# A change to a kernel

A Trainium2 kernel in raw Bass. Each change is traced through the code before it is run; then its result is given, and at the end why.

## The inputs

From the reference program:

~~~python
kernel_name = 'mk_conv_preact_d2_conv_nchw512_r2_324dd7'
~~~

The reference program's inputs, by name, type and shape:

~~~text
x: float32 [4, 256, 32, 32]
L0_conv_h_qkv_w: float32 [256, 384]
L0_conv_h_proj_w: float32 [128, 128]
L0_conv_h_proj_b: float32 [128]
L0_conv_l_q_w: float32 [256, 128]
L0_conv_l_kv_w: float32 [256, 256]
L0_conv_l_proj_w: float32 [128, 128]
L0_conv_l_proj_b: float32 [128]
L1_conv_weight: float32 [256, 256, 3, 3]
L1_conv_bias: float32 [256]
L1_conv_mask_weight: float32 [256]
L1_conv_filter: float32 [256, 1]
~~~

## The kernel

This version passes the check below. Parts that the changes do not touch are left out, as marked.

~~~python
from contextlib import ExitStack
import concourse.bass as bass
from concourse import mybir
F32 = mybir.dt.float32
F32R = mybir.dt.float32r
I32 = mybir.dt.int32
ALU = mybir.AluOpType
ACT = mybir.ActivationFunctionType
AX_X = mybir.AxisListType.X
P = 128
B, C, H, W = 4, 256, 32, 32
KT = C // P
HW = H * W
WS = 2
NW = WS * WS
HG, WG = H // WS, W // WS
G = HG * WG
HALF = 512
HEADS, HD = 4, 32
SCALE = HD ** -0.5
MT = G // P
LT = HEADS * MT
SC = 3 * HD
SM = SC + 2
NB = HW // P
TAPS = 9
POS = 4
ROWS = 3
WT = W // 2
RING = 3
GROUP = 8
EPS = 1e-5
ROUND = 12582912.0
MAGIC = 0x5F3759DF
IX_SUM = float(W * H * (H + 1) // 2)
LIN = 2.0 / (H - 1)
C_ID, C_GRP, C_HEAD, C_ONE = 0, P, 2 * P, 2 * P + HD
C_IX = C_ONE + HD
C_POS = C_IX + H
C_ALL = C_POS + H
SEL_COLS = NW * P
WQ, WK, WV, WLQ, WLK, WLV = (P * i for i in range(6))
WCOLS = 6 * P
LA_SLOT = (0, 1, 2, 0, 1, 2, 0, 1)
ST_SLOT = (0, 1, 0, 1, 1, 0, 2, 1)
PB_SLOT = (0, 1, 0, 2)
V_SUM, V_DIFF, V_LEFT, V_RIGHT = range(POS)
EVENTS = KT * POS
POS_MM = KT * ROWS * 3
OUT_MM = POS * POS_MM
CONV_MM = KT * OUT_MM
ROW_ORDER = ((0, -1, 1), (-1, 1, 0))
RAW_TAPS = TAPS * C
EARLY = 8
REST = (4, 3, 5, 3, 4, 8)
FRONT = (0, 0, 0, 0, 8, 5, 5, 5, 5, 5, 6, 10, 23)
WARM = (5, 0, 0, 0, 0, 0, 6, 1, 2, 4, 4)
N_GN, N_MASK, N_SOFT, N_POOL, N_BLOCKS, N_FOLD = 20, 17, 7, 4, 3, 4
GN_SENT, SOFT_READ = 4, 2
def wait_count(eng, sem, n):
    if not (isinstance(n, int) and n <= 0):
        eng.wait_ge(sem, n)
class Chain:
    def __init__(self, eng, sem, length, image):
        self.eng, self.sem, self.base, self.length, self.n = eng, sem, image * length, length, 0
    def __call__(self, ins):
        self.n += 1
        ins.then_inc(self.sem, 1)
        if self.n < self.length:
            self.eng.wait_ge(self.sem, self.base + self.n)
def build(nc, x, wqkv, whp, wlp, bh, bl, cw, cb, mw, filt, consts, selectors, out):
    with ExitStack() as ctx:
        def sb(name, shape, dt=F32):
            return ctx.enter_context(nc.sbuf_tensor(name, shape, dt))
        def sem(name):
            return ctx.enter_context(nc.semaphore(name))
# ... lines 77 to 87 left out
        xn = sb("xn", [P, KT, HW])
        p_w = sb("p_w", [P, HW], F32R)
        pool_hi, pool_lo = [p_w[:, i * KT * G:(i + 1) * KT * G].rearrange("p (k g) -> p k g", k=KT) for i in range(2)]
        q_w = sb("q_w", [P, HW])
        k_w = sb("k_w", [P, HW])
        v_w = sb("v_w", [P, HW])
        qs = sb("qs", [P, HEADS, HW], F32R)
        ks = sb("ks", [P, HEADS, G], F32R)
        lv = sb("lv", [P, MT, P])
        probs_at = nc.sbuf_base
        probs = sb("probs", [P, LT, HW])
        qk = probs[:, LT - NW:LT, :]
        xn_hi, xn_lo = [nc.alloc_sbuf_tensor_at(name, [P, KT, HW], F32R, offset=probs_at + (LT - NW + i * KT) * HW * 4)
                        for i, name in enumerate(("xn_hi", "xn_lo"))]
        pv = (q_w[:], k_w[:], xn[:, 0], xn[:, 1])
        lq_hi, lq_lo = probs[:, 0].bitcast(F32R), probs[:, 1]
        lk_hi, lk_lo = probs[:, 2, 0:G].bitcast(F32R), probs[:, 2, G:2 * G]
        lm_hi, lm_lo = probs[0:NB * HEADS, 3, 0:P].bitcast(F32R), probs[0:NB * HEADS, 3, P:2 * P]
        raw = probs[:, 2:4].rearrange("p a b -> p (a b)")
        raw_w = raw[:, 0:KT * WCOLS].rearrange("p (k n) -> p k n", k=KT)
        raw_sel = raw[:, KT * WCOLS:KT * WCOLS + SEL_COLS]
        s_soft = k_w[:].rearrange("p (n j r) -> p n j r", n=NB, j=NW)
        s_exp, s_hi = s_soft[:, :, :, 0:HEADS], s_soft[:, :, :, HEADS:2 * HEADS]
        s_max = sb("s_max", [P, NB, HEADS])
        s_den = sb("s_den", [P, NB, HEADS])
        l_max = sb("l_max", [P, P])
# ... lines 114 to 127 left out
        cps = ctx.enter_context(nc.psum_tensor("cps", [P, 2, HALF], F32))
        slot = [ctx.enter_context(nc.psum_tensor(f"slot{i}", [P, 2, HALF], F32)) for i in range(3)]
# ... lines 130 to 137 left out
        ones = sem("ones")
        gn_c = [sem("gn1_c"), sem("gn2_c")]
        gn_pe = [sem("gn1_pe"), sem("gn2_pe")]
        mask_c, soft_c, pool_c = sem("mask_c"), sem("soft_c"), sem("pool_c")
        xhi_ready, xn_ready = sem("xhi_ready"), sem("xn_ready")
        xlo_ready = sem("xlo_ready")
        proj_pe = sem("proj_pe")
        qkv_sb = sem("qkv_sb")
        lq_act, lq_dve = sem("lq_act"), sem("lq_dve")
        lk_act, lk_dve = sem("lk_act"), sem("lk_dve")
        stacked, max_stacked = sem("stacked"), sem("max_stacked")
        prod_ready = sem("prod_ready")
        ssum_pe, ssum_sb = sem("ssum_pe"), sem("ssum_sb")
        stok_pe, sexp = sem("stok_pe"), sem("sexp")
        pt_pe, pt_act = sem("pt_pe"), sem("pt_act")
        la_pe, la_max = sem("la_pe"), sem("la_max")
        lmt_pe, lm_dve = sem("lmt_pe"), sem("lm_dve")
        pb_pe, pv_ready = sem("pb_pe"), sem("pv_ready")
        pv_pool, pv_dve = sem("pv_pool"), sem("pv_dve")
        st_pe, st_exp = sem("st_pe"), sem("st_exp")
# ... lines 158 to 164 left out
        block = ctx.enter_context(nc.Block())
        def img(b, k, lo=0, n=HW):
            at = (b % RING) * KT * HW + k * HW + lo
            return xy[:, at:at + n]
        def run(step):
            for b in range(B):
                step(b, b == 0, b == B - 1)
        @block.sync
        def _(sp):
            def load(b):
                for k in range(KT):
                    sp.dma_start(img(b, k), x[b, k]).then_inc(x_in[b] if b else x_in[0][k], 16)
            load(0)
            sp.dma_start(cst[:], consts).then_inc(cst_in, 16)
            for c0, src in zip((WQ, WLQ, WLK), wqkv):
                for k in range(KT):
                    sp.dma_start(raw_w[:, k, c0:c0 + src.shape[2]], src[k]).then_inc(w_in, 16)
            for dst, src in ((raw_sel, selectors), (w_out[:, 0], whp), (w_out[:, 1], wlp), (bias[:, 0:1], bh),
                             (bias[:, 1:2], bl), (cbias[:], cb), (mwf[:, 0], mw), (mwf[:, 1], filt)):
                sp.dma_start(dst, src).then_inc(c_in, 16)
            def store(b, o):
                sp.wait_ge(conv_out, b * EVENTS + (o + 1) * POS)
                sp.dma_start(out[b, o], img(b, o)).then_inc(out_done, 16)
            def stack(b):
                def rows(to, part, parts):
                    sp.dma_start(to[HD * part:HD * (part + 1)].bitcast(F32), parts.bitcast(F32)).then_inc(stacked, 16)
                sp.wait_ge(lq_act, b + 1)
                rows(qs, 0, lq_hi)
                rows(qs, 2, lq_hi)
                sp.wait_ge(lq_dve, b + 1)
                rows(qs, 1, lq_lo)
                sp.wait_ge(lk_act, b * 2 + 1)
                rows(ks, 0, lk_hi)
                rows(ks, 1, lk_hi)
                sp.wait_ge(lk_dve, b + 1)
                rows(ks, 2, lk_lo)
            def stack_maxima(b):
                sp.wait_ge(lm_dve, (b + 1) * 2)
                for i, t in enumerate((lm_hi, lm_lo)):
                    sp.dma_start(qs[SC + i:SC + i + 1].bitcast(F32), t.bitcast(F32)).then_inc(max_stacked, 16)
            def step(b, first, last):
                if not first:
                    store(b - 1, 0)
                if not last:
                    stack(b + 1)
                    stack_maxima(b + 1)
                if not first:
                    store(b - 1, 1)
                if b + RING - 1 < B and not first:
                    sp.wait_ge(out_done, b * KT * 16)
                    load(b + RING - 1)
            for k in range(KT):
                sp.dma_start(raw_cw[:, k].rearrange("p r d c -> p (r d c)"), cw[k]).then_inc(cw_in, 16)
            stack(0)
            load(1)
            load(2)
            stack_maxima(0)
            run(step)
            for o in range(KT):
                store(B - 1, o)
            sp.wait_ge(out_done, B * KT * 16)
        CONST_LOADS = 8 * 16
        STACK, MAX_STACK = 6 * 16, 2 * 16
        @block.gpsimd
        def _(pool):
            def mask_sum(b, pooled):
                pool.wait_ge(mask_c, (b + 1) * N_MASK)
                pool.wait_ge(pool_c, pooled * N_POOL)
                for k in range(KT):
                    nc.gpsimd.tensor_tensor(mask[:, k].rearrange("p (h w) -> p h w", h=H),
# ... lines 235 to 237 left out
            def products(b):
                for j in range(NW):
                    nc.gpsimd.tensor_tensor(
                        qk[:, j].rearrange("p (n w) -> p n w", n=NW),
                        q_w[:].rearrange("p (n w) -> p n w", n=NW),
                        k_w[:, j * G:(j + 1) * G].unsqueeze(1).to_broadcast([P, NW, G]),
                        ALU.mult).then_inc(prod_ready, 1)
            def conv_weights(k):
                pool.wait_ge(cw_in, KT * 16)
                taps = raw_cw[:, k].rearrange("p r d c -> p d r c")
                done = k * 10
                def link(ins, wait):
                    ins.then_inc(cw_split, 1)
                    if wait:
                        pool.wait_ge(cw_split, done + wait)
                def high(pos, tap):
                    return nc.gpsimd.tensor_scalar(cw_hi[:, k, pos], taps[:, tap], 1.0, 0.0, ALU.mult, ALU.add)
# ... lines 255 to 267 left out
                link(high(V_DIFF, 0), 10)
                for pos, tap in ((V_SUM, 2), (V_DIFF, 0)):
                    low(pos, tap).then_inc(cw_ready, 1)
            def step(b, first, last):
                pool.wait_ge(proj_pe, b * 5 + 5)
                pool.wait_ge(qkv_sb, b * 3 + 2)
                wait_count(pool, mask_c, b * N_MASK)
                products(b)
                if first:
                    conv_weights(1)
                else:
                    mask_sum(b - 1, b + 1)
                pool.wait_ge(pv_ready, b * NW + 2)
                nc.gpsimd.tensor_tensor(pv[0], pv[0], pv[1], ALU.add).then_inc(pv_pool, 1)
            nc.gpsimd.memset(l_max[:], 0.0).then_inc(zeroed, 1)
            pool.wait_ge(w_split, 1)
            nc.gpsimd.tensor_tensor(w_lo[:], raw_w, w_hi[:].bitcast(F32), ALU.subtract).then_inc(w_split, 1)
            pool.wait_ge(w_split, 2)
            pool.wait_ge(pool_c, N_POOL)
            conv_weights(0)
            run(step)
            mask_sum(B - 1, B)
        @block.scalar
        def _(act):
# ... lines 292 to 298 left out
            def normalise_first():
                act.wait_ge(gn_c[0], N_GN)
                for k in range(KT):
                    scaled(0, k, xn_hi).then_inc(xhi_ready, 1)
            def normalise(b):
                act.wait_ge(gn_c[0], (b + 1) * N_GN)
                act.wait_ge(xlo_ready, b * KT)
                act.wait_ge(pool_c, b * N_POOL)
# ... lines 307 to 310 left out
                for k in range(KT):
                    act.wait_ge(xn_ready, b * KT + k + 1)
                    nc.scalar.copy(xn_hi[:, k], xn[:, k]).then_inc(xhi_ready, 1)
            def projections(b, first):
                wait_count(act, lpv_pe, b)
                act.wait_ge(proj_pe, b * 5 + 1)
                nc.scalar.copy(lq_hi, flat[0]).then_inc(lq_act, 1)
                act.wait_ge(proj_pe, b * 5 + 2)
                nc.scalar.copy(lk_hi, slot[1][:, 0, 0:G]).then_inc(lk_act, 1)
                nc.scalar.activation(lv[:].rearrange("p a b -> p (a b)"), slot[1][:, 1, 0:MT * P], ACT.Copy,
                                     scale=1.0 / NW).then_inc(lk_act, 1)
                wait_count(act, y_ready, b * KT)
                for i, (src, dst) in enumerate(((flat[2], q_w), (flat[0], k_w), (flat_cps if first else flat[1], v_w))):
                    act.wait_ge(proj_pe, b * 5 + i + 3)
                    nc.scalar.copy(dst[:], src).then_inc(qkv_sb, 1)
            def normalise_y(b, normalised):
                act.wait_ge(gn_c[1], (b + 1) * N_GN)
                act.wait_ge(xlo_ready, normalised * KT)
                act.wait_ge(pool_c, normalised * N_POOL)
                for k in range(KT):
                    nc.scalar.activation(xn[:, k], img(b, k), ACT.Identity, bias=gn[1][:, 6, k:k + 1],
                                         scale=gn[1][:, 5, k:k + 1]).then_inc(yn_ready, 1)
            def rectify(b, k):
                act.wait_ge(masked, b * KT + k + 1)
# ... lines 335 to 337 left out
                for k in range(KT):
                    act.wait_ge(v_f32, b * POS + phase * KT + k + 1)
                    nc.scalar.copy(v_hi[:, k, 2 * phase:2 * phase + 2].rearrange("p a b -> p (a b)"),
                                   mask[:, k]).then_inc(v_act, 1)
            def exp_scores(b, tiles):
                for i in tiles:
                    act.wait_ge(st_pe, b * LT + i + 1)
                    nc.scalar.activation(probs[:, i], flat[ST_SLOT[i]], ACT.Exp, scale=SCALE / NW)\
                        .then_inc(st_exp, 1)
            def step(b, first, last):
                if first:
                    act.wait_ge(w_in, 3 * KT * 16)
                    nc.scalar.copy(w_hi[:], raw_w).then_inc(w_split, 1)
                    normalise_first()
                projections(b, first)
                if not first:
                    normalise_y(b - 1, b + 1)
                    rectify(b - 1, 0)
                act.wait_ge(ssum_pe, b + 1)
                nc.scalar.copy(q_w[:], flat_cps if first else flat[0]).then_inc(ssum_sb, 1)
                if not first:
                    rectify(b - 1, 1)
                act.wait_ge(soft_c, b * N_SOFT + SOFT_READ)
                nc.scalar.activation(s_exp, s_exp, ACT.Exp, scale=SCALE).then_inc(sexp, 1)
                if not first:
                    conv_high(b - 1, 0)
                exp_scores(b, range(2))
                if not first:
                    conv_high(b - 1, 1)
                exp_scores(b, range(2, LT - NW))
                act.wait_ge(pt_pe, b + 1)
                nc.scalar.copy(p_w[:], flat[2]).then_inc(pt_act, 1)
                exp_scores(b, range(LT - NW, LT))
                if not last:
                    normalise(b + 1)
# ... lines 373 to 379 left out
        def _(dve):
# ... lines 381 to 424 left out
            def pooling(b):
                link = Chain(dve, pool_c, N_POOL, b)
                link(nc.vector.tensor_tensor(pool_t, xn[:, :, 0:2 * G], xn[:, :, 2 * G:4 * G], ALU.add))
                link(nc.vector.tensor_tensor(pool_s, pool_t[:, :, 0:G], pool_t[:, :, G:2 * G], ALU.add))
                link(nc.vector.tensor_copy(pool_hi[:], pool_s))
                link(nc.vector.tensor_tensor(pool_lo[:], pool_s, pool_hi[:].bitcast(F32), ALU.subtract))
# ... lines 431 to 444 left out
            def mask_parts(b):
                link = Chain(dve, mask_c, N_MASK, b)
                link.n = 1
                dve.wait_ge(mask_c, b * N_MASK + 1)
                g = gn[1]
                both = [t[:].rearrange("p k s n -> p (k s) n") for t in (rc, rw)]
                m4 = mu[:].rearrange("p k s -> p (k s)")
                link(nc.vector.tensor_tensor(both[1], both[0],
                                             cst[:, C_IX:C_IX + H].unsqueeze(1).to_broadcast([P, 2 * KT, H]), ALU.mult))
                link(nc.vector.tensor_reduce(m4, both[1], AX_X, ALU.add))
                link(nc.vector.tensor_tensor(sx[:, 0], mv[1][:, :, 0], g[:, 0], ALU.subtract))
                link(nc.vector.scalar_tensor_tensor(sx[:, 0], sx[:, 0], float(HW), g[:, 5], ALU.mult, ALU.mult))
                link(nc.vector.tensor_scalar(sx[:, 0], sx[:, 0], 1e-9, None, ALU.max))
                link(nc.vector.reciprocal(sx[:, 1], sx[:, 0]))
                link(nc.vector.tensor_tensor(sx[:, 1], sx[:, 1], g[:, 5], ALU.mult))
                link(nc.vector.scalar_tensor_tensor(mu[:], g[:, 0].unsqueeze(2).to_broadcast([P, KT, 2]), -IX_SUM,
                                                    mu[:], ALU.mult, ALU.add))
                link(nc.vector.tensor_tensor(mu[:], mu[:], sx[:, 1].unsqueeze(2).to_broadcast([P, KT, 2]), ALU.mult))
                link(nc.vector.tensor_scalar(m4, m4, 1.0, float(H), ALU.max, ALU.min))
                link(nc.vector.tensor_scalar(m4, m4, ROUND, -ROUND, ALU.add, ALU.add))
                link(nc.vector.tensor_scalar(m4, m4, LIN, -1.0 - LIN, ALU.mult, ALU.add))
                link(nc.vector.tensor_tensor(both[0], cst[:, C_POS:C_POS + H].unsqueeze(1).to_broadcast([P, 2 * KT, H]),
                                             m4.unsqueeze(2).to_broadcast([P, 2 * KT, H]), ALU.subtract))
                link(nc.vector.scalar_tensor_tensor(both[1], both[0], -1.0, both[0], ALU.mult, ALU.max))
                link(nc.vector.tensor_tensor(rw[:].rearrange("p k s n -> p k (s n)"),
                                             rw[:].rearrange("p k s n -> p k (s n)"),
                                             mwf[:, 2].unsqueeze(2).to_broadcast([P, KT, 2 * H]), ALU.mult))
                link(nc.vector.tensor_scalar(rw[:, :, 0], rw[:, :, 0], 1.0, None, ALU.add))
                assert link.n == N_MASK
# ... lines 474 to 494 left out
            def conv_low(b, k, phase):
                dve.wait_ge(v_act, b * POS + phase * KT + k + 1)
                part = slice(2 * phase, 2 * phase + 2)
                nc.vector.tensor_tensor(v_lo[:, k, part].rearrange("p a b -> p (a b)"), mask[:, k],
                                        v_hi[:, k, part].rearrange("p a b -> p (a b)").bitcast(F32),
                                        ALU.subtract).then_inc(v_dve, 1)
            def query_lo(b):
                dve.wait_ge(lq_act, b + 1)
                nc.vector.tensor_tensor(lq_lo, flat[0], lq_hi.bitcast(F32), ALU.subtract).then_inc(lq_dve, 1)
            def key_lo(b):
                dve.wait_ge(lk_act, b * 2 + 2)
                nc.vector.tensor_tensor(lk_lo, slot[1][:, 0, 0:G], lk_hi.bitcast(F32), ALU.subtract).then_inc(lk_dve, 1)
            def maxima(b, blocks):
                for n in blocks:
                    dve.wait_ge(la_pe, b * NB + n + 1)
                    nc.vector.tensor_reduce(l_max[:, bass.ds(n, HEADS, step=NB)],
                                            flat[LA_SLOT[n]].rearrange("p (h m) -> p h m", h=HEADS), AX_X, ALU.max,
                                            negate=True).then_inc(la_max, 1)
            def maxima_parts(b):
                dve.wait_ge(lmt_pe, b + 1)
                rows = slot[2][0:NB * HEADS, 0, 0:P]
                nc.vector.tensor_copy(lm_hi, rows).then_inc(lm_dve, 1)
                dve.wait_ge(lm_dve, b * 2 + 1)
                nc.vector.tensor_tensor(lm_lo, rows, lm_hi.bitcast(F32), ALU.subtract).then_inc(lm_dve, 1)
            def window_softmax(b):
                link = Chain(dve, soft_c, N_SOFT, b)
# ... lines 521 to 553 left out
            def carry():
                nc.vector.memset(idle[:], 0.0)
            def masks(b, meanwhile=lambda: None, afterwards=lambda: None):
                dve.wait_ge(y_ready, (b + 1) * KT)
                carry()
# ... lines 559 to 565 left out
            def front(b, older=None, first=False):
                def older_result(e):
                    if older is not None:
                        conv_result(older, (POS + e,))
                query_lo(b)
                key_lo(b)
                if not first:
                    masks(b - 1)
                    mask_parts(b - 1)
                maxima(b, range(6))
                older_result(V_SUM)
                maxima(b, range(6, NB))
                maxima_parts(b)
                older_result(V_DIFF)
                if not first:
                    for k in range(KT):
                        masked_image(b - 1, k)
                    conv_tiles(b - 1, 0, 0)
                window_softmax(b)
                if not first:
# ... lines 586 to 593 left out
                if not first:
                    for k in range(KT):
                        conv_low(b - 1, k, 1)
            def step(b, first, last):
                late = b + 1 == RING
                stats = Statistics(b + 1, 0)
                def next_statistics():
                    if not last:
                        dve.wait_ge(x_in[b + 1], KT * 16)
                        stats.of_channels()
                if not late:
                    next_statistics()
                for j in range(NW):
                    if j == 2:
                        if not first:
                            conv_result(b - 1, (V_SUM,))
                        if late:
                            next_statistics()
                        if not last:
                            stats.of_groups()
                    dve.wait_ge(pb_pe, b * NW + j + 1)
                    nc.vector.tensor_tensor(
                        pv[j].rearrange("p (n w) -> p n w", n=NW),
                        flat[PB_SLOT[j]].rearrange("p (n w) -> p n w", n=NW),
                        v_w[:, j * G:(j + 1) * G].unsqueeze(1).to_broadcast([P, NW, G]),
                        ALU.mult).then_inc(pv_ready, 1)
                dve.wait_ge(pv_ready, (b + 1) * NW)
                nc.vector.tensor_tensor(pv[2], pv[2], pv[3], ALU.add).then_inc(pv_dve, 1)
                dve.wait_ge(pv_dve, b * 2 + 1)
                dve.wait_ge(pv_pool, b + 1)
                nc.vector.tensor_tensor(q_w[:], pv[0], pv[2], ALU.add).then_inc(pv_dve, 1)
                if not last:
                    stats.scale_and_bias()
                if not first:
                    conv_result(b - 1, (V_DIFF,))
                link = Chain(dve, blocks_c, N_BLOCKS, b)
                blocks = v_w[:].rearrange("p (n c) -> p n c", c=HD)
                inv = s_den[:].rearrange("p n h -> p (n h)")
                for half in range(2):
                    h = slice(half * HALF, (half + 1) * HALF)
                    dve.wait_ge(lden_pe, b * 2 + half + 1)
                    ins = nc.vector.transpose(v_w[:, h], flat[2][:, h])
                link(ins)
                link(nc.vector.reciprocal(inv, blocks[:, :, 0]))
                link(nc.vector.transpose(blocks, inv.unsqueeze(2).to_broadcast([P, HW // HD, HD])))
                residual(b, 0, 1)
                dve.wait_ge(blocks_c, (b + 1) * N_BLOCKS)
                dve.wait_ge(lpv_pe, b + 1)
                nc.vector.tensor_tensor(k_w[:], flat[0], v_w[:], ALU.mult).then_inc(lnorm, 1)
                if not last:
                    split_input(b + 1)
                residual(b, 1, 2)
                if not last:
                    pooling(b + 1)
                if not first:
                    conv_result(b - 1, (V_LEFT, V_RIGHT))
                if last:
                    masks(b, lambda: conv_result(b - 1, (POS + V_SUM,)), lambda: conv_result(b - 1, (POS + V_DIFF,)))
                else:
                    front(b + 1, None if first else b - 1)
# ... lines 654 to 656 left out
            stats.scale_and_bias()
            dve.wait_ge(gn_c[0], N_GN)
            for k in range(KT):
                src = img(0, k).rearrange("p (hg a wg b) -> p a b hg wg", hg=HG, a=WS, wg=WG, b=WS)
                dst = xn[:, k].rearrange("p (a b hg wg) -> p a b hg wg", a=WS, b=WS, hg=HG)
                for a in range(WS):
                    ins = nc.vector.tensor_scalar(dst[:, a], src[:, a], gn[0][:, 5, k:k + 1], gn[0][:, 6, k:k + 1],
                                                  ALU.mult, ALU.add)
                ins.then_inc(xn_ready, 1)
                split_input(0, (k,))
            pooling(0)
            dve.wait_ge(c_in, CONST_LOADS)
            nc.vector.tensor_copy(sel[:].rearrange("p a b -> p (a b)"), raw_sel).then_inc(w_ready, 1)
            nc.vector.memset(ks[SC:SM].bitcast(F32), 1.0).then_inc(ones, 1)
            nc.vector.scalar_tensor_tensor(mwf[:, 2], mwf[:, 1], 1.0, mwf[:, 0], ALU.is_equal,
                                           ALU.mult).then_inc(w_ready, 1)
            dve.wait_ge(w_ready, 2)
            nc.vector.tensor_scalar(mwf[:, 2], mwf[:, 2], -1.0, None, ALU.mult).then_inc(w_ready, 1)
            dve.wait_ge(w_ready, 3)
            front(0, first=True)
# ... lines 677 to 691 left out
        def _(pe):
            def mm(dst, lhsT, rhs, start, stop):
                return nc.tensor.matmul(dst, lhsT, rhs, start=start, stop=stop)
            def split_mm(dst, lhsT, rhs, start=True, stop=True):
                mm(dst, lhsT[0], rhs[0], start, False)
                mm(dst, lhsT[0], rhs[1], False, False)
                return mm(dst, lhsT[1], rhs[0], False, stop)
            def halves(i):
                return slice(i * HALF, (i + 1) * HALF)
            class Convolution:
                def __init__(self, b, at=0):
                    self.b, self.at = b, at
                def more(self, n):
                    b = self.b
                    for i in range(self.at, min(self.at + n, CONV_MM)):
                        o, m = divmod(i, OUT_MM)
                        pos, m = divmod(m, POS_MM)
                        k, m = divmod(m, POS_MM // KT)
                        row, part = divmod(m, 3)
                        dy = ROW_ORDER[k][row]
                        begin, end = m == 0 and k == 0, m == POS_MM // KT - 1 and k == KT - 1
                        if m == 0 and o == 0 and pos in (V_SUM, V_LEFT):
                            pe.wait_ge(v_act, b * POS + pos + k + 1)
                            pe.wait_ge(v_dve, b * POS + pos + k + 1)
                        if begin:
                            wait_count(pe, conv_out, b * EVENTS + o * POS + pos - 1)
                        y0, y1 = max(0, -dy), min(H, H - dy)
                        ins = nc.tensor.matmul(cps[:, pos % 2, y0 * WT:y1 * WT],
                                               (cw_hi, cw_hi, cw_lo)[part][:, k, pos, dy + 1, o * P:(o + 1) * P],
                                               (v_hi, v_lo, v_hi)[part][:, k, pos, (y0 + dy) * WT:(y1 + dy) * WT],
                                               start=begin and pos < 2, stop=end, skip_group_check=pos >= 2)
                        if end:
                            ins.then_inc(conv_pe, 1)
                    self.at += n
            def keep_warm(n):
                for _ in range(n):
                    mm(cps[:, 0, 0:C_ALL], cst[:, C_ID:C_ID + P], cst[:, 0:C_ALL], True, True)
            class NoConvolution:
                at = 0
                def more(self, n):
                    pass
            def group_means(b, i):
                pe.wait_ge(gn_c[i], b * N_GN + GN_SENT)
                mm(slot[2][:, 0, 0:2 * KT], cst[:, C_GRP:C_GRP + P], mv[i][:].rearrange("p k s -> p (k s)"),
                   True, True).then_inc(gn_pe[i], 1)
            def project(to, c0, tile_ready=lambda k: None):
                for k in range(KT):
                    tile_ready(k)
                    for i in range(2):
                        last = split_mm(to[:, i], (w_hi[:, k, c0:c0 + P], w_lo[:, k, c0:c0 + P]),
                                        (xn_hi[:, k, halves(i)], xn_lo[:, k, halves(i)]), k == 0, k == KT - 1)
                last.then_inc(proj_pe, 1)
            def pooled_scores(b, i):
                h, t = divmod(i, MT)
                for half in range(2):
                    last = mm(slot[ST_SLOT[i]][:, half], ks[0:SM, h, t * P:(t + 1) * P], qs[0:SM, h, halves(half)],
                              True, True)
                last.then_inc(st_pe, 1)
            def by_head(s, lhsT, ready):
                for half in range(2):
                    for t in range(MT):
                        for h in range(HEADS):
                            last = mm(slot[s][HD * h:HD * (h + 1), half], lhsT(t, h), probs[:, h * MT + t, halves(half)],
                                      t == 0, t == MT - 1)
                    if ready is lden_pe or half == 1:
                        last.then_inc(ready, 1)
            def window_scores(b, to):
                for j in range(NW):
                    pe.wait_ge(prod_ready, b * NW + j + 1)
                    for half in range(2):
                        ins = mm(to[HD * j:HD * (j + 1), half], cst[:, C_HEAD:C_HEAD + HD], qk[:, j, halves(half)],
                                 True, True)
                ins.then_inc(ssum_pe, 1)
            def front(b, conv, first=False):
                starting = not first and isinstance(conv, NoConvolution)
# ... lines 767 to 778 left out
                for t in range(MT):
                    m = slice(t * P, (t + 1) * P)
                    for k in range(KT):
                        ins = split_mm(slot[1][:, 1, m], (pool_hi[:, k, m], pool_lo[:, k, m]),
                                       (w_hi[:, k, WLV:WLV + P], w_lo[:, k, WLV:WLV + P]), k == 0, k == KT - 1)
                ins.then_inc(proj_pe, 1)
                if not first:
                    pe.wait_ge(y_ready, b * KT)
                project(slot[2], WQ)
                pe.wait_ge(lq_dve, b + 1)
                project(slot[0], WK)
                conv.more(FRONT[0])
                if not first:
                    pe.wait_ge(qkv_sb, b * 3 + 1)
                    group_means(b - 1, 1)
                    pe.wait_ge(lk_act, (b + 1) * 2)
                    pe.wait_ge(lk_dve, b + 1)
                    project(slot[1], WV)
                conv.more(FRONT[1])
                for n in range(NB):
                    if n == 0:
                        pe.wait_ge(stacked, (b + 1) * STACK)
                        pe.wait_ge(qkv_sb, b * 3 + 2)
                    elif n == 1:
                        if first:
                            pe.wait_ge(lk_act, 2)
                            pe.wait_ge(lk_dve, 1)
                        else:
                            pe.wait_ge(qkv_sb, b * 3 + 3)
                    elif n == 2:
                        if not first:
                            pe.wait_ge(gn_c[1], (b - 1) * N_GN + GN_SENT + 1)
                    else:
                        pe.wait_ge(la_max, b * NB + n - 2)
                    for h in range(HEADS):
                        ins = mm(flat[LA_SLOT[n]][:, h * G:(h + 1) * G], qs[0:SC, h, n * P:(n + 1) * P], ks[0:SC, h],
                                 True, True)
                    ins.then_inc(la_pe, 1)
                    if first and n == 2:
                        project(cps, WV)
                    conv.more(FRONT[2 + n])
                    if starting:
                        keep_warm(WARM[1 + n])
                if first:
                    pe.wait_ge(qkv_sb, 3)
                    window_scores(b, cps)
                pe.wait_ge(la_max, (b + 1) * NB)
                if first:
                    pe.wait_ge(zeroed, 1)
                nc.tensor.transpose(slot[2][:, 0, 0:P], l_max[:], cst[:, C_ID:C_ID + P]).then_inc(lmt_pe, 1)
                conv.more(FRONT[10])
                if not first:
# ... lines 831 to 834 left out
                for n in range(NB):
                    ins = nc.tensor.transpose(slot[2][:, n // 4, (n % 4) * P:(n % 4 + 1) * P],
                                              q_w[:, n * P:(n + 1) * P], cst[:, C_ID:C_ID + P])
                ins.then_inc(stok_pe, 1)
                if first:
                    pe.wait_ge(ones, 1)
                pe.wait_ge(max_stacked, (b + 1) * MAX_STACK)
                for i in range(2):
                    pooled_scores(b, i)
                conv.more(FRONT[12])
                if not first:
                    Convolution(b - 1).more(EARLY)
            def rest(b, first, last):
                conv = NoConvolution() if first else Convolution(b - 1, EARLY)
                conv.more(REST[0])
                for i in range(2, LT - NW):
                    pe.wait_ge(st_exp, b * LT + i - 1)
                    pooled_scores(b, i)
                    conv.more(REST[1])
                pe.wait_ge(soft_c, (b + 1) * N_SOFT)
                for n in range(NB):
                    ins = nc.tensor.transpose(slot[2][:, n // 4, (n % 4) * P:(n % 4 + 1) * P],
                                              s_soft[:, n].rearrange("p j h -> p (j h)"), cst[:, C_ID:C_ID + P])
                ins.then_inc(pt_pe, 1)
                conv.more(REST[2])
                pe.wait_ge(pt_act, b + 1)
                for j in range(NW):
                    if j < 2:
                        pe.wait_ge(st_exp, b * LT + j + 3)
                    elif j == 2:
                        if not last:
                            group_means(b + 1, 0)
                        pe.wait_ge(pv_ready, b * NW + 1)
                    elif not last:
                        pe.wait_ge(gn_c[0], (b + 1) * N_GN + GN_SENT + 1)
                    for half in range(2):
                        ins = mm(slot[PB_SLOT[j]][:, half], sel[:, j], p_w[:, halves(half)], True, True)
                    ins.then_inc(pb_pe, 1)
                    conv.more(REST[3])
                for i in range(LT - NW, LT):
                    if i < LT - 1:
                        pe.wait_ge(pv_ready, b * NW + i - 2)
                    else:
                        pe.wait_ge(st_exp, b * LT + 5)
                    pooled_scores(b, i)
                    conv.more(REST[4])
                pe.wait_ge(st_exp, (b + 1) * LT)
                by_head(2, lambda t, h: cst[:, C_ONE:C_ONE + HD], lden_pe)
                pe.wait_ge(pv_dve, (b + 1) * 2)
                for half in range(2):
                    ins = mm(slot[1][:, half], w_out[:, 0], q_w[:, halves(half)], True, True)
                ins.then_inc(out_pe, 1)
                by_head(0, lambda t, h: lv[:, t, HD * h:HD * (h + 1)], lpv_pe)
                conv.more(REST[5])
                if first:
                    keep_warm(WARM[9])
                pe.wait_ge(lnorm, b + 1)
                for half in range(2):
                    ins = mm(slot[2][:, half], w_out[:, 1], k_w[:, halves(half)], True, True)
                ins.then_inc(out_pe, 1)
                conv.more(OUT_MM - conv.at)
                return conv
            def step(b, first, last):
                conv = rest(b, first, last)
                if first:
                    pe.wait_ge(cw_ready, 2 * KT)
                if not last:
                    front(b + 1, conv)
                else:
                    conv.more(POS_MM)
                    pe.wait_ge(y_ready, B * KT)
                    group_means(b, 1)
                    conv.more(OUT_MM)
# ... lines 908 to 910 left out
            pe.wait_ge(w_split, 2)
            pe.wait_ge(gn_c[0], N_GN)
            front(0, NoConvolution(), first=True)
            run(step)
# ... lines 915 to 925 left out
        for part in range(2):
# ... lines 927 to 930 left out
def kernel(x, L0_conv_h_qkv_w, L0_conv_h_proj_w, L0_conv_h_proj_b, L0_conv_l_q_w, L0_conv_l_kv_w, L0_conv_l_proj_w,
           L0_conv_l_proj_b, L1_conv_weight, L1_conv_bias, L1_conv_mask_weight, L1_conv_filter):
    import numpy as np
    import concourse.bacc as bacc
    from concourse.bass_utils import run_bass_kernel_spmd
    tiles = lambda a: np.ascontiguousarray(np.asarray(a).reshape(KT, P, -1))
    mixed = lambda a: np.asarray(a).reshape(C, HEADS, HD).transpose(0, 2, 1).reshape(C, P)
    cols = lambda a: np.ascontiguousarray(np.asarray(a).reshape(-1, P).T)
    arrays = {
        "x": np.ascontiguousarray(np.asarray(x).reshape(B, KT, P, HW)),
        "h_qkv": tiles(L0_conv_h_qkv_w), "l_q": tiles(mixed(L0_conv_l_q_w)),
        "l_kv": tiles(np.concatenate([mixed(L0_conv_l_kv_w[:, :P]), L0_conv_l_kv_w[:, P:]], 1)),
        "h_proj": np.ascontiguousarray(L0_conv_h_proj_w), "l_proj": np.ascontiguousarray(L0_conv_l_proj_w),
        "h_bias": cols(L0_conv_h_proj_b), "l_bias": cols(L0_conv_l_proj_b),
        "conv_w": tiles(np.asarray(L1_conv_weight).reshape(C, C, TAPS).transpose(1, 2, 0)),
        "conv_b": cols(L1_conv_bias), "mask_w": cols(L1_conv_mask_weight), "filt": cols(L1_conv_filter),
        "consts": constants()[0], "selectors": constants()[1],
    }
    nc = bacc.Bacc("TRN2", target_bir_lowering=False, num_devices=1)
    t = {n: nc.dram_tensor(n, a.shape, F32, kind="ExternalInput").ap() for n, a in arrays.items()}
    out = nc.dram_tensor("out", (B, KT, P, HW), F32, kind="ExternalOutput").ap()
# ... lines 952 to 956 left out
~~~

## The check

Each version is built for the chip and then run in the instruction-level simulator with its race detector on. The run must end, and the outputs must be finite and agree with the reference within bounds. A version can fail by a data race, a semaphore race, a deadlock, NaN or inf, wrong values, a read of memory that it has not written, or a refusal by the build. The simulator fills memory that was never written with NaN and refuses most reads of bytes that still belong to an earlier tile.

## Change 1, to the kernel above

~~~diff
--- before.py
+++ after.py
@@ -20,8 +20,6 @@
 SCALE = HD ** -0.5
 MT = G // P
 LT = HEADS * MT
-SC = 3 * HD
-SM = SC + 2
 NB = HW // P
 TAPS = 9
 POS = 4
@@ -42,7 +40,7 @@
 WQ, WK, WV, WLQ, WLK, WLV = (P * i for i in range(6))
 WCOLS = 6 * P
 LA_SLOT = (0, 1, 2, 0, 1, 2, 0, 1)
-ST_SLOT = (0, 1, 0, 1, 1, 0, 2, 1)
+ST_SLOT = ((0, 1), (0, 1), (1, 0), (2, 1))
 PB_SLOT = (0, 1, 0, 2)
 V_SUM, V_DIFF, V_LEFT, V_RIGHT = range(POS)
 EVENTS = KT * POS
@@ -91,8 +89,10 @@
         q_w = sb("q_w", [P, HW])
         k_w = sb("k_w", [P, HW])
         v_w = sb("v_w", [P, HW])
-        qs = sb("qs", [P, HEADS, HW], F32R)
-        ks = sb("ks", [P, HEADS, G], F32R)
+        lq_hi, lq_lo = sb("lq_hi", [P, HW], F32R), sb("lq_lo", [P, HW], F32R)
+        lk_hi, lk_lo = sb("lk_hi", [P, G], F32R), sb("lk_lo", [P, G], F32R)
+        top = sb("top", [P, HW], F32R)
+        one = sb("one", [P, P], F32R)
         lv = sb("lv", [P, MT, P])
         probs_at = nc.sbuf_base
         probs = sb("probs", [P, LT, HW])
@@ -100,8 +100,6 @@
         xn_hi, xn_lo = [nc.alloc_sbuf_tensor_at(name, [P, KT, HW], F32R, offset=probs_at + (LT - NW + i * KT) * HW * 4)
                         for i, name in enumerate(("xn_hi", "xn_lo"))]
         pv = (q_w[:], k_w[:], xn[:, 0], xn[:, 1])
-        lq_hi, lq_lo = probs[:, 0].bitcast(F32R), probs[:, 1]
-        lk_hi, lk_lo = probs[:, 2, 0:G].bitcast(F32R), probs[:, 2, G:2 * G]
         lm_hi, lm_lo = probs[0:NB * HEADS, 3, 0:P].bitcast(F32R), probs[0:NB * HEADS, 3, P:2 * P]
         raw = probs[:, 2:4].rearrange("p a b -> p (a b)")
         raw_w = raw[:, 0:KT * WCOLS].rearrange("p (k n) -> p k n", k=KT)
@@ -145,7 +143,7 @@
         qkv_sb = sem("qkv_sb")
         lq_act, lq_dve = sem("lq_act"), sem("lq_dve")
         lk_act, lk_dve = sem("lk_act"), sem("lk_dve")
-        stacked, max_stacked = sem("stacked"), sem("max_stacked")
+        max_stacked = sem("max_stacked")
         prod_ready = sem("prod_ready")
         ssum_pe, ssum_sb = sem("ssum_pe"), sem("ssum_sb")
         stok_pe, sexp = sem("stok_pe"), sem("sexp")
@@ -185,28 +183,14 @@
             def store(b, o):
                 sp.wait_ge(conv_out, b * EVENTS + (o + 1) * POS)
                 sp.dma_start(out[b, o], img(b, o)).then_inc(out_done, 16)
-            def stack(b):
-                def rows(to, part, parts):
-                    sp.dma_start(to[HD * part:HD * (part + 1)].bitcast(F32), parts.bitcast(F32)).then_inc(stacked, 16)
-                sp.wait_ge(lq_act, b + 1)
-                rows(qs, 0, lq_hi)
-                rows(qs, 2, lq_hi)
-                sp.wait_ge(lq_dve, b + 1)
-                rows(qs, 1, lq_lo)
-                sp.wait_ge(lk_act, b * 2 + 1)
-                rows(ks, 0, lk_hi)
-                rows(ks, 1, lk_hi)
-                sp.wait_ge(lk_dve, b + 1)
-                rows(ks, 2, lk_lo)
             def stack_maxima(b):
                 sp.wait_ge(lm_dve, (b + 1) * 2)
                 for i, t in enumerate((lm_hi, lm_lo)):
-                    sp.dma_start(qs[SC + i:SC + i + 1].bitcast(F32), t.bitcast(F32)).then_inc(max_stacked, 16)
+                    sp.dma_start(top[i:P:HD].bitcast(F32), t.bitcast(F32)).then_inc(max_stacked, 16)
             def step(b, first, last):
                 if not first:
                     store(b - 1, 0)
                 if not last:
-                    stack(b + 1)
                     stack_maxima(b + 1)
                 if not first:
                     store(b - 1, 1)
@@ -215,7 +199,6 @@
                     load(b + RING - 1)
             for k in range(KT):
                 sp.dma_start(raw_cw[:, k].rearrange("p r d c -> p (r d c)"), cw[k]).then_inc(cw_in, 16)
-            stack(0)
             load(1)
             load(2)
             stack_maxima(0)
@@ -224,7 +207,7 @@
                 store(B - 1, o)
             sp.wait_ge(out_done, B * KT * 16)
         CONST_LOADS = 8 * 16
-        STACK, MAX_STACK = 6 * 16, 2 * 16
+        MAX_STACK = 2 * 16
         @block.gpsimd
         def _(pool):
             def mask_sum(b, pooled):
@@ -271,7 +254,7 @@
             def step(b, first, last):
                 pool.wait_ge(proj_pe, b * 5 + 5)
                 pool.wait_ge(qkv_sb, b * 3 + 2)
-                wait_count(pool, mask_c, b * N_MASK)
+                wait_count(pool, gn_c[1], b * N_GN)
                 products(b)
                 if first:
                     conv_weights(1)
@@ -314,9 +297,9 @@
             def projections(b, first):
                 wait_count(act, lpv_pe, b)
                 act.wait_ge(proj_pe, b * 5 + 1)
-                nc.scalar.copy(lq_hi, flat[0]).then_inc(lq_act, 1)
+                nc.scalar.copy(lq_hi[:], flat[0]).then_inc(lq_act, 1)
                 act.wait_ge(proj_pe, b * 5 + 2)
-                nc.scalar.copy(lk_hi, slot[1][:, 0, 0:G]).then_inc(lk_act, 1)
+                nc.scalar.copy(lk_hi[:], slot[1][:, 0, 0:G]).then_inc(lk_act, 1)
                 nc.scalar.activation(lv[:].rearrange("p a b -> p (a b)"), slot[1][:, 1, 0:MT * P], ACT.Copy,
                                      scale=1.0 / NW).then_inc(lk_act, 1)
                 wait_count(act, y_ready, b * KT)
@@ -341,9 +324,12 @@
                                    mask[:, k]).then_inc(v_act, 1)
             def exp_scores(b, tiles):
                 for i in tiles:
+                    part, pair = divmod(i, 2)
+                    t, half = divmod(part, 2)
                     act.wait_ge(st_pe, b * LT + i + 1)
-                    nc.scalar.activation(probs[:, i], flat[ST_SLOT[i]], ACT.Exp, scale=SCALE / NW)\
-                        .then_inc(st_exp, 1)
+                    nc.scalar.activation(probs[:, pair * 2 * MT + t:pair * 2 * MT + t + MT + 1:MT,
+                                               half * HALF:(half + 1) * HALF],
+                                         slot[ST_SLOT[part][pair]][:], ACT.Exp, scale=SCALE / NW).then_inc(st_exp, 1)
             def step(b, first, last):
                 if first:
                     act.wait_ge(w_in, 3 * KT * 16)
@@ -500,16 +486,19 @@
                                         ALU.subtract).then_inc(v_dve, 1)
             def query_lo(b):
                 dve.wait_ge(lq_act, b + 1)
-                nc.vector.tensor_tensor(lq_lo, flat[0], lq_hi.bitcast(F32), ALU.subtract).then_inc(lq_dve, 1)
+                nc.vector.tensor_tensor(lq_lo[:], flat[0], lq_hi[:].bitcast(F32), ALU.subtract).then_inc(lq_dve, 1)
             def key_lo(b):
                 dve.wait_ge(lk_act, b * 2 + 2)
-                nc.vector.tensor_tensor(lk_lo, slot[1][:, 0, 0:G], lk_hi.bitcast(F32), ALU.subtract).then_inc(lk_dve, 1)
+                nc.vector.tensor_tensor(lk_lo[:], slot[1][:, 0, 0:G], lk_hi[:].bitcast(F32), ALU.subtract).then_inc(lk_dve, 1)
             def maxima(b, blocks):
                 for n in blocks:
                     dve.wait_ge(la_pe, b * NB + n + 1)
-                    nc.vector.tensor_reduce(l_max[:, bass.ds(n, HEADS, step=NB)],
-                                            flat[LA_SLOT[n]].rearrange("p (h m) -> p h m", h=HEADS), AX_X, ALU.max,
-                                            negate=True).then_inc(la_max, 1)
+                    block, pair = n - n % 2, n % 2
+                    nc.vector.tensor_reduce(
+                        l_max[:, 0:HEADS * NB].rearrange("p (h n) -> p h n", n=NB)
+                        [:, 2 * pair:2 * pair + 2, block:block + 2],
+                        slot[LA_SLOT[n]][:].rearrange("p h (n m) -> p h n m", n=2), AX_X, ALU.max,
+                        negate=True).then_inc(la_max, 1)
             def maxima_parts(b):
                 dve.wait_ge(lmt_pe, b + 1)
                 rows = slot[2][0:NB * HEADS, 0, 0:P]
@@ -571,11 +560,12 @@
                 key_lo(b)
                 if not first:
                     masks(b - 1)
-                    mask_parts(b - 1)
                 maxima(b, range(6))
                 older_result(V_SUM)
                 maxima(b, range(6, NB))
                 maxima_parts(b)
+                if not first:
+                    mask_parts(b - 1)
                 older_result(V_DIFF)
                 if not first:
                     for k in range(KT):
@@ -667,7 +657,7 @@
             pooling(0)
             dve.wait_ge(c_in, CONST_LOADS)
             nc.vector.tensor_copy(sel[:].rearrange("p a b -> p (a b)"), raw_sel).then_inc(w_ready, 1)
-            nc.vector.memset(ks[SC:SM].bitcast(F32), 1.0).then_inc(ones, 1)
+            nc.vector.memset(one[:].bitcast(F32), 1.0).then_inc(ones, 1)
             nc.vector.scalar_tensor_tensor(mwf[:, 2], mwf[:, 1], 1.0, mwf[:, 0], ALU.is_equal,
                                            ALU.mult).then_inc(w_ready, 1)
             dve.wait_ge(w_ready, 2)
@@ -741,12 +731,34 @@
                         last = split_mm(to[:, i], (w_hi[:, k, c0:c0 + P], w_lo[:, k, c0:c0 + P]),
                                         (xn_hi[:, k, halves(i)], xn_lo[:, k, halves(i)]), k == 0, k == KT - 1)
                 last.then_inc(proj_pe, 1)
-            def pooled_scores(b, i):
-                h, t = divmod(i, MT)
-                for half in range(2):
-                    last = mm(slot[ST_SLOT[i]][:, half], ks[0:SM, h, t * P:(t + 1) * P], qs[0:SM, h, halves(half)],
-                              True, True)
-                last.then_inc(st_pe, 1)
+            def rows_of(h):
+                return slice(HD * h, HD * (h + 1))
+            def pooled_scores(b, part):
+                t, half = divmod(part, 2)
+                m, q = slice(t * P, (t + 1) * P), halves(half)
+                for step in range(4):
+                    for h in range(HEADS):
+                        r = rows_of(h)
+                        to = slot[ST_SLOT[part][h // 2]][:, h % 2]
+                        if step < 3:
+                            ins = mm(to, (lk_hi, lk_hi, lk_lo)[step][r, m], (lq_hi, lq_lo, lq_hi)[step][r, q],
+                                     step == 0, False)
+                        else:
+                            r = slice(HD * h, HD * h + 2)
+                            ins = mm(to, one[r], top[r, q], False, True)
+                            if h % 2:
+                                ins.then_inc(st_pe, 1)
+            def largest_scores(b, n):
+                for block in range(2):
+                    q = slice((n + block) * P, (n + block + 1) * P)
+                    for step in range(3):
+                        for h in range(HEADS):
+                            r = rows_of(h)
+                            ins = mm(slot[LA_SLOT[n + h // 2]][:, h % 2, block * G:(block + 1) * G],
+                                     (lq_hi, lq_lo, lq_hi)[step][r, q], (lk_hi, lk_hi, lk_lo)[step][r],
+                                     step == 0, step == 2)
+                            if step == 2 and block == 1 and h % 2:
+                                ins.then_inc(la_pe, 1)
             def by_head(s, lhsT, ready):
                 for half in range(2):
                     for t in range(MT):
@@ -795,28 +807,23 @@
                     pe.wait_ge(lk_dve, b + 1)
                     project(slot[1], WV)
                 conv.more(FRONT[1])
-                for n in range(NB):
+                for n in range(0, NB, 2):
                     if n == 0:
-                        pe.wait_ge(stacked, (b + 1) * STACK)
-                        pe.wait_ge(qkv_sb, b * 3 + 2)
-                    elif n == 1:
                         if first:
+                            pe.wait_ge(qkv_sb, 2)
                             pe.wait_ge(lk_act, 2)
                             pe.wait_ge(lk_dve, 1)
                         else:
                             pe.wait_ge(qkv_sb, b * 3 + 3)
-                    elif n == 2:
-                        if not first:
+                    else:
+                        pe.wait_ge(la_max, b * NB + n - 1)
+                        if n == 2 and not first:
                             pe.wait_ge(gn_c[1], (b - 1) * N_GN + GN_SENT + 1)
-                    else:
-                        pe.wait_ge(la_max, b * NB + n - 2)
-                    for h in range(HEADS):
-                        ins = mm(flat[LA_SLOT[n]][:, h * G:(h + 1) * G], qs[0:SC, h, n * P:(n + 1) * P], ks[0:SC, h],
-                                 True, True)
-                    ins.then_inc(la_pe, 1)
+                    largest_scores(b, n)
                     if first and n == 2:
                         project(cps, WV)
                     conv.more(FRONT[2 + n])
+                    conv.more(FRONT[3 + n])
                     if starting:
                         keep_warm(WARM[1 + n])
                 if first:
@@ -839,18 +846,16 @@
                 if first:
                     pe.wait_ge(ones, 1)
                 pe.wait_ge(max_stacked, (b + 1) * MAX_STACK)
-                for i in range(2):
-                    pooled_scores(b, i)
+                pooled_scores(b, 0)
                 conv.more(FRONT[12])
                 if not first:
                     Convolution(b - 1).more(EARLY)
             def rest(b, first, last):
                 conv = NoConvolution() if first else Convolution(b - 1, EARLY)
                 conv.more(REST[0])
-                for i in range(2, LT - NW):
-                    pe.wait_ge(st_exp, b * LT + i - 1)
-                    pooled_scores(b, i)
-                    conv.more(REST[1])
+                pe.wait_ge(st_exp, b * LT + 2)
+                pooled_scores(b, 1)
+                conv.more(2 * REST[1])
                 pe.wait_ge(soft_c, (b + 1) * N_SOFT)
                 for n in range(NB):
                     ins = nc.tensor.transpose(slot[2][:, n // 4, (n % 4) * P:(n % 4 + 1) * P],
@@ -871,13 +876,11 @@
                         ins = mm(slot[PB_SLOT[j]][:, half], sel[:, j], p_w[:, halves(half)], True, True)
                     ins.then_inc(pb_pe, 1)
                     conv.more(REST[3])
-                for i in range(LT - NW, LT):
-                    if i < LT - 1:
-                        pe.wait_ge(pv_ready, b * NW + i - 2)
-                    else:
-                        pe.wait_ge(st_exp, b * LT + 5)
-                    pooled_scores(b, i)
-                    conv.more(REST[4])
+                for part in range(2, NW):
+                    pe.wait_ge(pv_ready, b * NW + part + 1)
+                    pe.wait_ge(st_exp, b * LT + part + 2)
+                    pooled_scores(b, part)
+                    conv.more(2 * REST[4])
                 pe.wait_ge(st_exp, (b + 1) * LT)
                 by_head(2, lambda t, h: cst[:, C_ONE:C_ONE + HD], lden_pe)
                 pe.wait_ge(pv_dve, (b + 1) * 2)
@@ -934,12 +937,10 @@
     import concourse.bacc as bacc
     from concourse.bass_utils import run_bass_kernel_spmd
     tiles = lambda a: np.ascontiguousarray(np.asarray(a).reshape(KT, P, -1))
-    mixed = lambda a: np.asarray(a).reshape(C, HEADS, HD).transpose(0, 2, 1).reshape(C, P)
     cols = lambda a: np.ascontiguousarray(np.asarray(a).reshape(-1, P).T)
     arrays = {
         "x": np.ascontiguousarray(np.asarray(x).reshape(B, KT, P, HW)),
-        "h_qkv": tiles(L0_conv_h_qkv_w), "l_q": tiles(mixed(L0_conv_l_q_w)),
-        "l_kv": tiles(np.concatenate([mixed(L0_conv_l_kv_w[:, :P]), L0_conv_l_kv_w[:, P:]], 1)),
+        "h_qkv": tiles(L0_conv_h_qkv_w), "l_q": tiles(L0_conv_l_q_w), "l_kv": tiles(L0_conv_l_kv_w),
         "h_proj": np.ascontiguousarray(L0_conv_h_proj_w), "l_proj": np.ascontiguousarray(L0_conv_l_proj_w),
         "h_bias": cols(L0_conv_h_proj_b), "l_bias": cols(L0_conv_l_proj_b),
         "conv_w": tiles(np.asarray(L1_conv_weight).reshape(C, C, TAPS).transpose(1, 2, 0)),
~~~

### Trace

1. Hunks in order.
- Constants: `SC`, `SM` removed; `ST_SLOT` becomes four pairs of slots.
- SBUF: `qs`, `ks` go; `lq_hi/lo`, `lk_hi/lo`, `top`, `one` come. The `probs` views of lq/lk go.
- Semaphore `stacked` and SP's `stack` go. `stack_maxima` targets `top[i:P:HD]`.
- GpSimd: the wait before `products` moves from `mask_c` to `gn_c[1]`.
- ACT: `exp_scores` writes two half rows of `probs` per instruction.
- DVE: `maxima` reduces two heads × two blocks; `mask_parts` moves behind `maxima_parts`; the memset fills `one`.
- PE: K=32 row-tiled `pooled_scores` and `largest_scores`, with new waits and regrouped convolution.
- Host: `mixed` goes.

2. Space and layout. Removed: 16384 + 4096 B per partition. Added: 4·1024·2 + 1024·2 + 4096 + 512 = 14848 B. It shrinks. Natural weight columns put head h, dim d at row 32h+d, which is what `rows_of(h)` selects. `l_kv` still carries K in its first 128 columns and V after, as the `WLK`/`WLV` slices need.

3. Who writes the new operands before PE reads them? ACT writes `lq_hi[:]` and `lk_hi[:]`, DVE the lo parts. PE keeps `pe.wait_ge(lq_dve, b + 1)` before the WK projection, and DVE had waited `lq_act`. For the first image n=0 waits `lk_act` 2 and `lk_dve` 1; later images wait both before `project(slot[1], WV)`. Thus the removed `stacked` wait loses nothing. Overwriting for the next image: ACT's `wait_count(act, lpv_pe, b)` follows every score matmul of the previous image in PE order, and the lo writers wait behind ACT. Closed.

4. `largest_scores` slots, `LA_SLOT = (0,1,2,0,1,2,0,1)`.
- n=0: slots 0, 1. First image: `qkv_sb` 2 frees slot 0, the lk waits free slot 1. Later: `qkv_sb` 3b+3 covers both.
- n=2: slots 2, 0. Wait `la_max` 8b+1 frees slot 0. Slot 2 held WQ (ACT's first qkv copy) and the group mean, covered by `GN_SENT + 1`.
- n=4: slots 1, 2; `la_max` 8b+3 covers reductions 0..2.
- n=6: slots 0, 1; `la_max` 8b+5 covers reductions 3 and 4.
`la_pe` rises at h=1 and h=3 of block 1, step 2: two per n, eight per image. The Trainium skill states that matmuls complete in program order, so the h=1 increment covers banks 0 and 1 of that slot. Closed.

5. Do row tiles collide in PSUM? The skill's PSUM page says that different row tiles must not write one bank at the same time. Heads 0..3 go to (slot A, bank 0), (A, 1), (B, 0), (B, 1): one bank each. Both blocks of a head share its bank and its row tile. Block 1's `start` clears the bank's written bits, but block 0 ended with `stop` and its data stays. Within a block, steps 1 and 2 add to step 0. When a slot changes heads (slot 0 at n=0 and n=2), the `la_max` wait lies between. No collision.

6. `maxima`. For n=5: block=4, pair=1; output is columns of heads 2, 3 and blocks 4, 5. Input `[P, 2, 2, 256]` from slot 2 matches what PE put there in the n=4 call, h=2 and h=3. All 32 columns h·8+n are filled by n=0..7. The transpose gives row h·8+n; 32×128 elements flatten into 4×1024, exactly (h, query) for `top` partitions i, 32+i, 64+i, 96+i. The old DMA also joined unequal shapes of equal element count; here the partition step is in dim 0. PE reads only `top[32h:32h+2]`, both rows written, after `max_stacked`. `one` is wholly set, under `ones`. Rewriting `top` needs the next `lm_dve`, hence the next `lmt_pe`, behind all old reads.

7. `pooled_scores`. Products are hi·hi, hi·lo, lo·hi, then K=2 ones times the negated maxima, `start=False`. Operand starts 0/32/64/96 agree between both operands, which the skill's tiling rule admits. `st_pe` gets two per part, eight per image.
Slots:
- Part 0: 0, 1 after all `la_max`. The non-first window-score release of slot 0 lies in omitted lines; ACT shows it reading `flat[0]`, and the old tile 0 used the same slot.
- Part 1: 0, 1 after `st_exp` 8b+2.
- pb j=0 waits 8b+3 and j=1 waits 8b+4: slots 0, 1 read.
- Part 2: slots 1, 0; `pv_ready` 4b+3 and `st_exp` 8b+4.
- Part 3: slots 2, 1; `pv_ready` 4b+4 and `st_exp` 8b+5, where i=4 read slot 1. Slot 0 with i=5 is untouched until `by_head(0)`, after all `st_exp`.
Closed.

8. Exp destinations. i=1 writes `probs[4]`, `probs[6]`, first half, far earlier than before. They alias `qk`. PE's `window_scores` reads precede stok and the scores in the first image; for later images the call is omitted, but ACT's `ssum_pe` wait comes before `exp_scores` on ACT, so all `qk` reads are finished. `xn_hi/lo` were last read by the projections, behind `st_pe`. For pair=1, t=1 the slice 5:8:2 gives rows 5 and 7, i.e. h·2+t for heads 2, 3. Each row gets both halves: parts 0,1 are t=0, parts 2,3 are t=1. `lm_hi` in row 3 is hit at part 2, after `max_stacked`. `raw_w` in row 2 was consumed before `w_split` 2, which PE waited on.

9. Deadlock through regrouped convolution? Front totals at n=2, 4, 6: 13, 23, 33, as before at each pair's end. V_SUM finishes at 18, inside n=4; DVE's `older_result(V_SUM)` follows six maxima, which the n=4 call completes. Position 2 starts at 36, in `FRONT[10]`, after that result can run. Rest: 12, 18, 23, 35, 43, 51, 59; position 2 at 36 needs V_SUM's result, which DVE makes before pv j=2, already waited by part 2. No cycle.

10. `mask_parts` later. Its waits concern `mask_c`; 16 links plus one give 17. GpSimd's `mask_sum` still waits the full count, and `masked_image` comes after. If `products` still waited `mask_c`, it would only be later; it now waits `gn_c[1]`. Could that wait have protected `qk` from something in `masks`? The printed `mask_parts` touches `cst, rc, rw, mu, sx, mwf, gn, mv`, none a shown view of `probs`; `line_sums` and the declarations are omitted, so this cannot be decided, and no printed line shows a conflict.

11. Weighing. No printed fault remains. The riskiest new access is the early exp into `probs[4]`/`probs[6]` over `qk`, closed by ACT's `ssum_pe` wait; the residue is the hidden scratch behind the relaxed GpSimd wait. The forecast is a pass.

Verdict before the run: it passes the check (chance of passing: 75 in 100).

### Result

The version passed the check.

## Why change 1 passed

A near version failed with a data race:

~~~text
PsumBankConflict: PSUM bank conflict (core 0): PE WRITE(slot0) and the earlier PE WRITE(slot0) both use PSUM bank 2, partitions 0-31, and nothing orders them: the earlier instruction is PE instruction #69 and engine PE is only synchronized with PE instructions through #60. PSUM collision: two Tensor Engine matmuls from different row tiles (stationary operands at SBUF partitions 0 and 32, tiling mode 32x128) write the same PSUM bank quadrant (partitions 0-127 and 0-127) without ordering. The PE array runs different row tiles of one tiling mode concurrently; on trn2 this is NRT error 1004 (PSUM_COLLISION) at 4 or more fp32 columns per matmul and silently wrong sums at 1-2 columns.
[cut]
~~~

From that version to this one:

~~~diff
--- before.py
+++ after.py
@@ -494,7 +494,10 @@
                 for n in blocks:
                     dve.wait_ge(la_pe, b * NB + n + 1)
-                    nc.vector.tensor_reduce(l_max[:, bass.ds(n, HEADS, step=NB)],
-                                            flat[LA_SLOT[n]].rearrange("p (h m) -> p h m", h=HEADS), AX_X, ALU.max,
-                                            negate=True).then_inc(la_max, 1)
+                    block, pair = n - n % 2, n % 2
+                    nc.vector.tensor_reduce(
+                        l_max[:, 0:HEADS * NB].rearrange("p (h n) -> p h n", n=NB)
+                        [:, 2 * pair:2 * pair + 2, block:block + 2],
+                        slot[LA_SLOT[n]][:].rearrange("p h (n m) -> p h n m", n=2), AX_X, ALU.max,
+                        negate=True).then_inc(la_max, 1)
             def maxima_parts(b):
                 dve.wait_ge(lmt_pe, b + 1)
@@ -747,14 +750,13 @@
                                 ins.then_inc(st_pe, 1)
             def largest_scores(b, n):
-                for rnd in range(2):
+                for block in range(2):
+                    q = slice((n + block) * P, (n + block + 1) * P)
                     for step in range(3):
-                        for i in range(HEADS):
-                            block, bank = n + i // 2, i % 2
-                            h = 2 * bank + (i // 2 + rnd) % 2
+                        for h in range(HEADS):
                             r = rows_of(h)
-                            ins = mm(flat[LA_SLOT[block]][:, h * G:(h + 1) * G],
-                                     (lq_hi, lq_lo, lq_hi)[step][r, block * P:(block + 1) * P],
-                                     (lk_hi, lk_hi, lk_lo)[step][r], step == 0, step == 2)
-                            if rnd and step == 2 and bank:
+                            ins = mm(slot[LA_SLOT[n + h // 2]][:, h % 2, block * G:(block + 1) * G],
+                                     (lq_hi, lq_lo, lq_hi)[step][r, q], (lk_hi, lk_hi, lk_lo)[step][r],
+                                     step == 0, step == 2)
+                            if step == 2 and block == 1 and h % 2:
                                 ins.then_inc(la_pe, 1)
             def by_head(s, lhsT, ready):
~~~

The place most likely to break is `largest_scores`. Its K=32 operands `[r, q]` start at partitions 0, 32, 64 and 96, so each head is its own row tile. The PSUM page and the message give the same rule: different row tiles of one tiling mode must not write one bank quadrant unordered. Program order on PE does not supply that order.

The line that holds is `slot[LA_SLOT[n + h // 2]][:, h % 2, block * G:(block + 1) * G]`. Heads 0 to 3 get four different banks, and both blocks of a head stay in that head's bank and row tile. Slot 0 passes from heads 0, 1 to heads 2, 3 at n=2, behind `pe.wait_ge(la_max, b * NB + n - 1)`.

The near version wrote `flat[LA_SLOT[block]][:, h * G:(h + 1) * G]`. With G=256 and 512-column banks, heads 0 and 1 share bank 0 of a slot. For block n its `rnd` loop put head 0 there first, then head 1, and for block n+1 the reverse, with no wait between. The message names slot0 and stationary partitions 0 and 32. The likely pair is a head 0 matmul of `rnd` 0 and a head 1 matmul of `rnd` 1.

The `maxima` read changed to match: two heads and two blocks per slot.

On a chip. No chip run of this version is shown, and a pass in the simulator leaves that open.

The trace in hindsight. The forecast was right. Step 5 decided it, with one bank per head and the `la_max` wait where a slot changes heads; step 4's slot counts support it. Step 11 ranked the early exp over `qk` as riskier, while the near version broke at the place that step 5 closed. Recounted: 14848 B added against 20480 B removed, front convolution totals 13, 23, 33, and 17 mask counts all hold. Part of step 7 (slot 0 after the later window scores), step 8 (those scores' place) and step 10 (scratch in `masks`) rested on left-out lines. The pass settles these doubts for the simulator only.

To carry over. When a matmul is split into row tiles of one tiling mode by starting operands at partitions 0, 32, 64 and 96, list the PSUM bank each tile writes, and require a different bank or quadrant per tile, or a wait that covers the earlier tile's matmul or an explicit drain before a bank quadrant changes tile.
